# Gated matrix-memory cross-attention layer followed by a mixture-of-experts feed-forward

A Trainium2 kernel in raw Bass, and a series of changes to it. Each change is traced through the code, then its result is given.

The kernel runs as a series of blocks: normalisation with gate projections and scores, gate scans, the weighted sum over the context, a router, a shared expert, the routed experts and the final gather. Inside a block each engine runs its own stream over 128-row tiles, with one buffer per tile parity (`qkT[p]`, `qn[p]`, `vbd[p]`) and counting semaphores between the streams. `done(t)` is t + 3 and `freed(t)` is t + 1, because producers seed most semaphores with `DEPTH` = 2 so that the first use of each parity's buffer passes. In the weighted-sum block, groups of `CT` = 4 tiles share one buffer `hh`, which the vector engine fills and GpSimd adds into `x_all`, counted by `x_ready`. In the router block the scalar engine copies transposed tiles into `qkT[p]`, and SP stores them to `xT_dram`, counted by `xT_st[p]`.

## The inputs

The reference program's inputs, by name, type and shape:

~~~text
x: float32 [32, 64, 256]
ctx_2048: float32 [32, 64, 256]
g_xattn: float32 [1]
g_ffn: float32 [1]
L0_xattn_Wi: float32 [768, 16]
L0_xattn_bi: float32 [16]
L0_xattn_Wf: float32 [768, 16]
L0_xattn_bf: float32 [16]
L0_xattn_ln_scale: float32 [256]
L0_ffn_gate_w: float32 [60, 256]
L0_ffn_shared_gate_w: float32 [1, 256]
L0_ffn_w13: float32 [60, 352, 256]
L0_ffn_w2: float32 [60, 256, 176]
L0_ffn_se_gate_up_w: float32 [1408, 256]
L0_ffn_se_down_w: float32 [256, 704]
~~~

## The kernel

This version passes the check below. Parts that the changes do not touch are left out, as marked.

~~~python
import concourse.bass as bass
from concourse import mybir
from contextlib import ExitStack
def flamingo_layer(nc, x, ctx, w_i, b_i, w_f, b_f, ln_scale, g_x, g_f,
                   router_w, w13, w2, se_w13, se_w2, consts, out):
    fp32, bf16, i32, u32 = mybir.dt.float32, mybir.dt.bfloat16, mybir.dt.int32, mybir.dt.uint32
    ALU, ACT, AX = mybir.AluOpType, mybir.ActivationFunctionType, mybir.AxisListType
    P = 128
    N, E = x.shape
    S = 64
    T = N // P
    NH = w_i.shape[1]
    DH = E // NH
    KC = E // P
    TG = P // NH
    G = T // TG
    NG = 2 * NH
    VW = DH + 1
    PAD = S // 2
    CT = 4
    DEPTH = 2
    NEG = -3.0e38
    NR = router_w.shape[1]
    NE = NR - 1
    K4 = 4
    I2 = w13.shape[1] // KC
    I = I2 // 2
    IH = I // 2
    SUB = se_w13.shape[0] // P
    WB = 4
    NB = (N * K4 - NE) // P + NE
    NB += -NB % WB
    def done(t):
        return t + 1 + DEPTH
    def freed(t):
        return t + 1
    g_dram = nc.dram_tensor("g_dram", (2 * T, NH * S), fp32).ap()
    xT_dram = nc.dram_tensor("xT_dram", (T * P, E), fp32).ap()
    slot_x = nc.dram_tensor("slot_x", (NB * P, E), fp32).ap()
    slot_y = nc.dram_tensor("slot_y", (NB * P, E), fp32).ap()
    with ExitStack() as stack:
        def sb(name, shape, dt=fp32):
            return stack.enter_context(nc.sbuf_tensor(name, shape, dt))
        def sem(name):
            return stack.enter_context(nc.semaphore(name))
        bank = stack.enter_context(nc.psum_tensor("bank", [P, 8, 512], fp32))
# ... lines 47 to 51 left out
        HC = P // DH
# ... lines 53 to 56 left out
        fills, at = cst[:, at:at + T], at + T
        seq_mask, at = cst[:, at:at + 2], at + 2
        wi_sb = sb("wi_sb", [P, 3 * KC, NG])
        wctx = sb("wctx", [P, KC, NG])
# ... lines 61 to 81 left out
        dd = [sb(f"dd{b}", [P, NH * S]) for b in range(4)]
        vbd = [sb(f"vbd{p}", [P, NH // 2, 2, 2, VW]) for p in range(2)]
        half = sb("half", [P, CT * NH])
        h_all = sb("h_all", [P, T * NH * VW])
        hh = sb("hh", [P, CT * NH * DH])
        hq = sb("hq", [P, CT * NH * DH])
        hs = sb("hs", [P, 2, CT * NH])
        NZ = 31
        ZW = NB * E // NZ
        zeros = sb("zeros", [P, ZW])
        ones_b = sb("ones_b", [P, P], bf16)
        tri_b = sb("tri_b", [P, P], bf16)
        rw = sb("rw", [P, KC, NR])
        gf = sb("gf", [P, 1])
        used = {}
        def within(big, n, rows=P):
# ... lines 98 to 118 left out
        EP = 32
# ... lines 120 to 136 left out
        pool_step, dve_step, act_step, pe_step = sem("pool_step"), sem("dve_step"), sem("act_step"), sem("pe_step")
        zeros_ready, cleared, s_se, s_r = sem("zeros_ready"), sem("cleared"), sem("s_se"), sem("s_r")
        ctx_in = [sem(f"ctx_in{p}") for p in range(2)]
        rstd_in, rstd_sq = sem("rstd_in"), sem("rstd_sq")
# ... lines 141 to 153 left out
        with nc.Block() as block:
            @block.sync
            def _(sp):
                sp.dma_start(cst[:, :], consts).then_inc(s_c, 16)
                xr = x.rearrange("(t p) e -> p t e", p=P)
                cr = ctx.rearrange("(t p) e -> p t e", p=P)
                for h in range(4):
                    r = slice(h * T // 4, (h + 1) * T // 4)
                    c = slice(h * T * E // 4, (h + 1) * T * E // 4)
                    sp.dma_start(x_all[:, c].rearrange("p (t e) -> p t e", e=E), xr[:, r, :]).then_inc(s_x, 16)
                for h in range(4):
                    r = slice(h * T // 4, (h + 1) * T // 4)
                    c = slice(h * T * E // 4, (h + 1) * T * E // 4)
                    sp.dma_start(ctx_all[:, c].rearrange("p (t e) -> p t e", e=E), cr[:, r, :]).then_inc(s_w, 16)
                def load_ctx(t, p):
                    sp.wait_ge(tr_done, freed(t))
                    sp.dma_start(ct[p][:, :], ctx[bass.ds(t * P, P), :]).then_inc(ctx_in[p], 16)
                paired(sp, load_ctx)
            @block.gpsimd
            def _(pool):
                pool.memset(zeros[:, :], 0.0).then_inc(zeros_ready, 1)
                pool.memset(ones_b[:, :], 1.0)
                pool.memset(half[:, :], -0.5)
                pool.wait_ge(s_c, 16)
                for p in range(2):
                    for b in range(2):
                        pool.tensor_copy(vbd[p][:, :, b, :, DH], seq_mask[:, b:b + 1].unsqueeze(2).to_broadcast([P, NH // 2, 2]))
                pool.memset(scan[0][:, :, 0:PAD], NEG)
                pool.memset(scan[1][:, :, 0:PAD], NEG)
            @block.vector
            def _(dve):
# ... lines 185 to 195 left out
                var = mv[:, :].rearrange("p (t c) -> p t c", c=2)[:, :, 1]
                nc.vector.tensor_scalar(rstd[:, :], var, 1.0e-5, None, ALU.add).then_inc(rstd_in, 1)
                dve.wait_ge(rstd_sq, 1)
                after(dve, dve_step, nc.vector.reciprocal(rstd[:, :], rstd[:, :]))
                def norm(t, p):
                    dve.wait_ge(tr_done, freed(t))
                    nc.vector.tensor_scalar(qn[p][:, :], x_all[:, bass.ds(t * E, E)], mv[:, bass.ds(t * 2, 1)],
                                            rstd[:, bass.ds(t, 1)], ALU.subtract, ALU.mult).then_inc(qn_ready, 1)
                def spread(t, p):
                    dve.wait_ge(qkT_ready, done(t))
                    dve.wait_ge(scores_done, freed(t))
                    nc.vector.tensor_tensor(qbd[p][:, :, :, :],
                                            qkT[p][:, 0:KC, :].unsqueeze(2).to_broadcast([P, KC, HC, P]),
                                            head_mask.unsqueeze(1).unsqueeze(3).to_broadcast([P, KC, HC, P]),
                                            ALU.mult).then_inc(qbd_ready, 1)
                def step(t, p):
                    norm(t + 1, 1 - p)
                    spread(t, p)
                dve.wait_ge(s_c, 16)
                norm(0, 0)
                paired(dve, step, 0, T - 2)
                step(T - 2, 0)
                spread(T - 1, 1)
            @block.scalar
            def _(act):
                act.sem_inc(qkT_ready, DEPTH)
                act.sem_inc(gates_out, DEPTH)
                act.sem_inc(scores_out, DEPTH)
                act.dma_start(wi_sb[:, :, 0:NH], w_i.rearrange("(c p) h -> p c h", p=P)).then_inc(s_w, 16)
                act.dma_start(wi_sb[:, :, NH:NG], w_f.rearrange("(c p) h -> p c h", p=P)).then_inc(s_w, 16)
                act.dma_start(bias_bc[:, 0:NH], b_i.partition_broadcast(P)).then_inc(s_w, 16)
                act.dma_start(bias_bc[:, NH:NG], b_f.partition_broadcast(P)).then_inc(s_w, 16)
                act.dma_start(lnsc[:, :], ln_scale.partition_broadcast(P)).then_inc(s_w, 16)
                act.dma_start(gx[:, :], g_x.partition_broadcast(P)).then_inc(s_w, 16)
                act.dma_start(gf[:, :], g_f.partition_broadcast(P)).then_inc(s_r, 16)
                act.dma_start(rw[:, :, :], router_w.rearrange("(c p) n -> p c n", p=P)).then_inc(s_r, 16)
                act.wait_ge(rstd_in, 1)
                nc.scalar.activation(rstd[:, :], rstd[:, :], ACT.Sqrt).then_inc(rstd_sq, 1)
                def copy_qkT(t, p):
                    act.wait_ge(tr_done, done(t))
                    act.wait_ge(scores_done, freed(t))
                    nc.scalar.activation(qkT[p][:, :, :], bank[:, 4 + p, :].rearrange("p (c s) -> p c s", s=P),
                                         ACT.Copy).then_inc(qkT_ready, 1)
                def copy_out(t, p):
                    act.wait_ge(gates_done, done(t))
                    nc.scalar.activation(gates[:, bass.ds(t * NG, NG)], bank[:, 6 + p, 0:NG], ACT.Copy).then_inc(gates_out, 1)
                    act.wait_ge(scores_done, done(t))
                    dst = s_all[:, bass.ds(t * NH * S, NH * S)].rearrange("p (c m) -> p c m", c=KC)
                    nc.scalar.activation(dst, bank[:, 2 * p:2 * p + 2, :], ACT.Copy).then_inc(scores_out, 1)
                def step(t, p):
                    copy_qkT(t + 1, 1 - p)
                    copy_out(t, p)
                copy_qkT(0, 0)
                paired(act, step, 0, T - 2)
                step(T - 2, 0)
                copy_out(T - 1, 1)
# ... lines 252 to 298 left out
        with nc.Block() as block:
            @block.vector
            def _(dve):
                dve.wait_ge(s_w, 16 * 10)
                after(dve, dve_step, nc.vector.tensor_tensor(gates3, gates3, bias_bc[:, :].unsqueeze(1).to_broadcast([P, T, NG]), ALU.add))
                f = gates3[:, :, NH:NG]
                nc.vector.scalar_tensor_tensor(th(sc), f, -1.0, f, ALU.mult, ALU.min).then_inc(z_ready, 1)
                dve.wait_ge(l_ready, 1)
                nc.vector.scalar_tensor_tensor(th(lf[:, :]), f, 0.0, th(sc), ALU.min, ALU.subtract).then_inc(lf_ready, 1)
# ... lines 308 to 324 left out
            def _(act):
                act.wait_ge(z_ready, 1)
                after(act, act_step, nc.scalar.activation(sc, sc, ACT.Exp))
                nc.scalar.activation(sc, sc, ACT.Ln, bias=1.0).then_inc(l_ready, 1)
                act.wait_ge(m_ready, 1)
                nc.scalar.activation(m_all[:, :], m_all[:, :], ACT.Exp, scale=-1.0).then_inc(em_ready, 1)
                nc.scalar.activation(gx[:, :], gx[:, :], ACT.Tanh)
            @block.tensor
            def _(pe):
                pe.wait_ge(lf_ready, 1)
                nc.tensor.matmul(bank[:, 0, 0:T * NH], tri_seq, lf[:, :], start=True, stop=True).then_inc(f_done, 1)
                pe.wait_ge(a_ready, 1)
                for g in range(G):
                    ins = nc.tensor.transpose(bank[:, 1, g * P:(g + 1) * P], a_all[:, g * P:(g + 1) * P], ident)
                ins.then_inc(aT_done, 1)
                pe.wait_ge(g_ready, 1)
                for g in range(G):
                    ins = nc.tensor.transpose(bank[:, 2, g * P:(g + 1) * P], gcum[:, 2 * g:2 * g + 2, :].rearrange("p b s -> p (b s)"), ident)
                ins.then_inc(gT_done, 1)
            @block.sync
            def _(sp):
                sp.wait_ge(g_ready, 1)
                gd = g_dram.rearrange("(g t b) (h s) -> g b t h s", g=G, b=2, s=S)
                for g in range(G):
                    for b in range(2):
                        for t in range(TG):
                            sp.dma_start(gd[g, b, t, :, :], gcum[t * NH:(t + 1) * NH, 2 * g + b, :]).then_inc(g_out, 16)
                sp.wait_ge(g_out, 16 * 2 * T)
        gb_in = [sem(f"gb_in{p}") for p in range(2)]
        d_ready, dm_ready, e_ready, c_ready, vt_ready, h_done, h_out = (
            sem(n) for n in ("d_ready", "dm_ready", "e_ready", "c_ready", "vt_ready", "h_done", "h_out"))
        hc_ready, sq_ready, var_ready, rs_ready, hn_ready, x_ready = (
            sem(n) for n in ("hc_ready", "sq_ready", "var_ready", "rs_ready", "hn_ready", "x_ready"))
        lnsc_ready = sem("lnsc_ready")
        NCH = CT * NH
        NQ = T // CT
        DB = len(dd)
        hh3 = hh[:, :].rearrange("p (h d) -> p h d", d=DH)
        hq3 = hq[:, :].rearrange("p (h d) -> p h d", d=DH)
        r0, r1 = hs[:, 0, :], hs[:, 1, :]
        def hs3(v):
            return v.rearrange("p (h s) -> p h s", s=S)
        with nc.Block() as block:
            @block.sync
            def _(sp):
                clear = slot_x.rearrange("(p n) e -> p (n e)", p=P)
                def load_g(t, p):
                    sp.wait_ge(d_ready, freed(t))
                    for b in range(2):
                        sp.dma_start(gb[p][b * S:(b + 1) * S, :], g_dram[bass.ds(t * 2 + b, 1), :].to_broadcast([S, NH * S])).then_inc(gb_in[p], 16)
                with sp.Fori(0, T // 2) as it:
                    for p in range(2):
                        load_g(it * 2 + p, p)
                        sp.dma_start(clear[:, bass.ds((it * 2 + p) * ZW, ZW)], zeros[:, :]).then_inc(cleared, 16)
                for z in range(T, NZ):
                    sp.dma_start(clear[:, z * ZW:(z + 1) * ZW], zeros[:, :]).then_inc(cleared, 16)
            @block.gpsimd
            def _(pool):
                pool.sem_inc(d_ready, DEPTH)
                pool.sem_inc(vt_ready, DEPTH)
                def spread(t, p, d, rounds, first):
                    pool.wait_ge(gb_in[p], rounds * 32)
                    if not first:
                        pool.wait_ge(h_done, t - DB + 1 + DEPTH)
                    pool.tensor_tensor(hs3(dd[d][:, :]), a_all[:, bass.ds(t * NH, NH)].unsqueeze(2).to_broadcast([P, NH, S]),
                                       hs3(gb[p][:, :]), ALU.subtract).then_inc(d_ready, 1)
                    pool.wait_ge(h_done, freed(t))
                    for b in range(2):
                        ins = pool.tensor_tensor(vbd[p][:, :, b, :, 0:DH],
                                                 ctx_all[:, bass.ds(t * E, E)].rearrange("p (j h d) -> p j h d", h=2, d=DH),
                                                 seq_mask[:, b:b + 1].unsqueeze(2).unsqueeze(3).to_broadcast([P, NH // 2, 2, DH]), ALU.mult)
                    ins.then_inc(vt_ready, 1)
                def root(c):
                    pool.wait_ge(var_ready, c + 1)
                    pool.tensor_tensor(r1, r1, half[:, :], ALU.pow).then_inc(rs_ready, 1)
                def residual(c):
                    pool.wait_ge(hn_ready, c + 1)
                    pool.tensor_tensor(hh[:, :].rearrange("p (t e) -> p t e", e=E), hh[:, :].rearrange("p (t e) -> p t e", e=E),
                                       lnsc[:, :].unsqueeze(1).to_broadcast([P, CT, E]), ALU.mult).then_inc(pool_norm, 1)
                    pool.wait_ge(pool_norm, c + 1)
                    xs = x_all[:, bass.ds(c * (CT * E), CT * E)]
                    pool.tensor_tensor(xs, xs, hh[:, :], ALU.add).then_inc(x_ready, 1)
                def body(it, norm):
                    for u in range(CT):
                        spread(it * CT + u, u % 2, u, it * 2 + u // 2 + 1, not norm)
                        if norm and u == 2:
                            root(it - 1)
                        if norm and u == 3:
                            residual(it - 1)
                body(0, False)
                pool.wait_ge(lnsc_ready, 1)
                with pool.Fori(1, NQ) as it:
                    body(it, True)
                root(NQ - 1)
                residual(NQ - 1)
            @block.vector
            def _(dve):
                dve.sem_inc(dm_ready, DEPTH)
                dve.sem_inc(c_ready, DEPTH)
                nc.vector.tensor_scalar(lnsc[:, :], lnsc[:, :], gx[:, 0:1], None, ALU.mult).then_inc(lnsc_ready, 1)
                def clip(t, d):
                    dve.wait_ge(d_ready, done(t))
                    nc.vector.scalar_tensor_tensor(hs3(dd[d][:, :]), hs3(dd[d][:, :]), 0.0,
                                                   neg_mask.unsqueeze(1).to_broadcast([P, NH, S]), ALU.min, ALU.add).then_inc(dm_ready, 1)
                def weigh(t, d):
                    dve.wait_ge(e_ready, done(t))
                    nc.vector.tensor_tensor(dd[d][:, :], dd[d][:, :], s_all[:, bass.ds(t * NH * S, NH * S)], ALU.mult).then_inc(c_ready, 1)
                PER = 6
                def norm(c, part, n=[0]):
                    def link(ins):
                        n[0] += 1
                        ins.then_inc(dve_norm, 1)
                        dve.wait_ge(dve_norm, c * PER + n[0])
                    if part == 0:
                        n[0] = 0
                        h4 = h_all[:, bass.ds(c * (NCH * VW), NCH * VW)].rearrange("p (h d) -> p h d", d=VW)
                        dve.wait_ge(h_out, c * CT + CT + DEPTH)
                        link(nc.vector.scalar_tensor_tensor(r0, h4[:, :, DH], -1.0, h4[:, :, DH], ALU.mult, ALU.max))
                        link(nc.vector.tensor_tensor(r0, r0, m_all[:, bass.ds(c * NCH, NCH)], ALU.max))
                        link(nc.vector.tensor_scalar(r0, r0, 1.0e-6, None, ALU.add))
                        link(nc.vector.reciprocal(r0, r0))
                        dve.wait_ge(x_ready, c)
                        link(nc.vector.tensor_tensor(hh3, h4[:, :, 0:DH], r0.unsqueeze(2).to_broadcast([P, NCH, DH]), ALU.mult))
                        link(nc.vector.tensor_reduce(r1, hh3, AX.X, ALU.add))
                        nc.vector.scalar_tensor_tensor(hh3, r1.unsqueeze(2).to_broadcast([P, NCH, DH]), -1.0 / DH, hh3, ALU.mult, ALU.add).then_inc(hc_ready, 1)
                        assert n[0] == PER
                    if part == 1:
                        dve.wait_ge(sq_ready, c + 1)
                        nc.vector.tensor_reduce(r1, hq3, AX.X, ALU.add).then_inc(dve_sum, 1)
                        dve.wait_ge(dve_sum, c + 1)
                        nc.vector.tensor_scalar(r1, r1, 1.0 / DH, 1.0e-6, ALU.mult, ALU.add).then_inc(var_ready, 1)
                    if part == 2:
                        dve.wait_ge(rs_ready, c + 1)
                        nc.vector.tensor_tensor(hh3, hh3, r1.unsqueeze(2).to_broadcast([P, NCH, DH]), ALU.mult).then_inc(hn_ready, 1)
                def body(it, first, last):
                    for u in range(CT):
                        if not (last and u == CT - 1):
                            clip(it * CT + u + 1, (u + 1) % CT)
                        if not first:
                            norm(it - 1, u)
# ... lines 465 to 504 left out
            def _(pe):
                pe.sem_inc(h_done, DEPTH)
                with pe.Fori(0, NQ) as it:
                    for u in range(CT):
                        t, p = it * CT + u, u % 2
                        pe.wait_ge(c_ready, done(t))
                        pe.wait_ge(vt_ready, done(t))
                        pe.wait_ge(h_out, freed(t))
                        for j in range(NH // 2):
                            at = (j % 4) * 4 * VW
                            ins = nc.tensor.matmul(bank[:, 2 * p + j // 4, at:at + 4 * VW], dd[u][:, j * P:(j + 1) * P],
                                                   vbd[p][:, j, :, :, :].rearrange("p b h d -> p (b h d)"), start=True, stop=True)
                        ins.then_inc(h_done, 1)
        xn_ready, xT_done, xT_copied, lg_done, lg_out, xn_kept, r5_in, r5_sq = (
            sem(n) for n in ("xn_ready", "xT_done", "xT_copied", "lg_done", "lg_out", "xn_kept", "r5_in", "r5_sq"))
        xT_st = [sem(f"xT_st{p}") for p in range(2)]
        with nc.Block() as block:
            @block.vector
            def _(dve):
                dve.sem_inc(xn_ready, DEPTH)
                for t in range(T):
                    ins = nc.vector.bn_stats(out=stats[:, t, :], in_=x_all[:, t * E:(t + 1) * E])
                after(dve, dve_step, ins)
                for t in range(T):
                    ins = nc.vector.bn_aggr(out=mv[:, 2 * t:2 * t + 2], in_=stats[:, t, :])
                after(dve, dve_step, ins)
                var = mv[:, :].rearrange("p (t c) -> p t c", c=2)[:, :, 1]
                nc.vector.tensor_scalar(rstd[:, :], var, 1.0e-5, None, ALU.add).then_inc(r5_in, 1)
                nc.vector.tensor_copy(tri_b[:, :], tri_all)
                dve.wait_ge(r5_sq, 1)
                after(dve, dve_step, nc.vector.reciprocal(rstd[:, :], rstd[:, :]))
                def norm(t, p):
                    dve.wait_ge(xT_done, freed(t))
                    dve.wait_ge(xn_kept, freed(t))
                    nc.vector.tensor_scalar(qn[p][:, :], x_all[:, bass.ds(t * E, E)], mv[:, bass.ds(t * 2, 1)],
                                            rstd[:, bass.ds(t, 1)], ALU.subtract, ALU.mult).then_inc(xn_ready, 1)
                paired(dve, norm)
            @block.gpsimd
            def _(pool):
                pool.sem_inc(xn_kept, DEPTH)
                def keep(t, p):
                    pool.wait_ge(xn_ready, done(t))
                    pool.tensor_copy(xn_all[:, bass.ds(t * E, E)], qn[p][:, :]).then_inc(xn_kept, 1)
                paired(pool, keep)
            @block.scalar
            def _(act):
                act.sem_inc(xT_copied, DEPTH)
                act.sem_inc(lg_out, DEPTH)
                act.dma_start(se13[:, :, :], se_w13.rearrange("(j p) n -> p j n", p=P)).then_inc(s_se, 16)
                act.dma_start(se2[:, :, :], se_w2.rearrange("(j p) n -> p j n", p=IH)).then_inc(s_se, 16)
                act.wait_ge(r5_in, 1)
                nc.scalar.activation(rstd[:, :], rstd[:, :], ACT.Sqrt).then_inc(r5_sq, 1)
                with act.Fori(0, T // 2) as it:
                    for p in range(2):
                        t = it * 2 + p
                        act.wait_ge(xT_done, done(t))
                        act.wait_ge(lg_done, freed(t))
                        act.wait_ge(xT_st[p], it * 16)
                        nc.scalar.activation(qkT[p][:, 0:KC, :], bank[:, 4 + p, 0:E].rearrange("p (c s) -> p c s", s=P),
                                             ACT.Copy).then_inc(xT_copied, 1)
                        act.wait_ge(lg_done, done(t))
                        nc.scalar.activation(lg_all[:, bass.ds(t * NR, NR)], bank[:, 6 + p, 0:NR], ACT.Copy).then_inc(lg_out, 1)
            @block.sync
            def _(sp):
                with sp.Fori(0, T // 2) as it:
                    for p in range(2):
                        t = it * 2 + p
                        sp.wait_ge(xT_copied, done(t))
                        sp.dma_start(xT_dram[bass.ds(t * P, P), :], qkT[p][:, 0:KC, :].rearrange("p c s -> p (c s)")).then_inc(xT_st[p], 16)
            @block.tensor
            def _(pe):
                pe.sem_inc(xT_done, DEPTH)
                pe.sem_inc(lg_done, DEPTH)
                pe.wait_ge(s_r, 32)
                def transposes(t, p):
                    pe.wait_ge(xn_ready, done(t))
                    pe.wait_ge(xT_copied, freed(t))
                    for c in range(KC):
                        ins = nc.tensor.transpose(bank[:, 4 + p, c * P:(c + 1) * P], qn[p][:, c * P:(c + 1) * P], ident)
                    ins.then_inc(xT_done, 1)
                def logits(t, p):
                    pe.wait_ge(xT_copied, done(t))
                    pe.wait_ge(lg_out, freed(t))
                    for c in range(KC):
                        ins = nc.tensor.matmul(bank[:, 6 + p, 0:NR], qkT[p][:, c, :], rw[:, c, :], start=(c == 0), stop=(c == KC - 1))
                    ins.then_inc(lg_done, 1)
                def step(t, p):
                    transposes(t + 1, 1 - p)
                    logits(t, p)
                transposes(0, 0)
                paired(pe, step, 0, T - 2)
                step(T - 2, 0)
                logits(T - 1, 1)
# ... lines 598 to 601 left out
        HB = T // 2
        with nc.Block() as block:
            @block.vector
            def _(dve):
# ... lines 606 to 612 left out
                step(ins)
                nc.vector.tensor_tensor(tn(prob), lg[:, :, 0:NE], top[:, :, 0].unsqueeze(2).to_broadcast([P, T, NE]), ALU.subtract)
                step(nc.vector.tensor_copy(topf[:, :, :], topi[:, :, 0:K4]))
                nc.vector.tensor_copy(sgate[:, :], lg[:, :, NE])
                nc.vector.tensor_tensor(tn(wk[:, :], K4), top[:, :, 0:K4], top[:, :, 0].unsqueeze(2).to_broadcast([P, T, K4]), ALU.subtract).then_inc(e_in, 1)
                for k in range(K4):
                    ins = nc.vector.tensor_tensor(tn(oh[k]), iota_e.unsqueeze(1).to_broadcast([P, T, NE]),
                                                  topf[:, :, k].unsqueeze(2).to_broadcast([P, T, NE]), ALU.is_equal)
                ins.then_inc(oh_ready, 1)
                dve.wait_ge(e_out, 1)
                step(nc.vector.tensor_reduce(zsum[:, :], tn(prob), AX.X, ALU.add))
                nc.vector.tensor_scalar(sgate[:, :], sgate[:, :], 1.0, None, ALU.add)
                step(nc.vector.reciprocal(zsum[:, :], zsum[:, :]))
                nc.vector.tensor_scalar(zsum[:, :], zsum[:, :], gf[:, 0:1], None, ALU.mult)
                step(nc.vector.reciprocal(sgate[:, :], sgate[:, :]))
                nc.vector.tensor_scalar(sgate[:, :], sgate[:, :], gf[:, 0:1], None, ALU.mult)
                step(nc.vector.tensor_tensor(tn(wk[:, :], K4), tn(wk[:, :], K4), zsum[:, :].unsqueeze(2).to_broadcast([P, T, K4]), ALU.mult))
                dve.wait_ge(rank_done, 1)
                pad = 8 * NE
# ... lines 632 to 645 left out
                step(nc.vector.tensor_tensor(cnt[:, :], cnt[:, :], tex[:, (T - 1) * NE:T * NE], ALU.add))
                step(nc.vector.tensor_tensor(cmp[:, :, :], cnt[:, :].unsqueeze(2).to_broadcast([P, NE, T]),
                                             fills.unsqueeze(1).to_broadcast([P, NE, T]), ALU.is_gt))
                step(nc.vector.tensor_reduce(nblk[:, :], cmp[:, :, :], AX.X, ALU.add))
                step(nc.vector.tensor_copy(ecum[0][:, EP:], nblk[:, :]))
# ... lines 651 to 655 left out
                nc.vector.tensor_tensor(nblk[:, :], ends, nblk[:, :], ALU.subtract)
                step(nc.vector.tensor_scalar(cmp[:, :, 0], ends, iota_p, None, ALU.is_le))
                step(nc.vector.tensor_reduce(eob[:, :], cmp[:, :, 0], AX.X, ALU.add))
                nc.vector.tensor_scalar(eob[:, :], eob[:, :], float(NE - 1), None, ALU.min).then_inc(eob_ready, 1)
                step(nc.vector.tensor_scalar(nblk[:, :], nblk[:, :], float(P), None, ALU.mult))
                step(nc.vector.tensor_tensor(tn(pos), tn(tex), nblk[:, :].unsqueeze(1).to_broadcast([P, T, NE]), ALU.add))
                for b in range(2):
                    r = slice(b * HB * NE, (b + 1) * HB * NE)
                    ins = nc.vector.tensor_tensor(pos[:, r], pos[:, r], bank[:, b, 0:HB * NE], ALU.add)
                step(ins)
                for kk in range(K4):
                    step(nc.vector.tensor_tensor(prob, pos, oh[kk], ALU.mult))
                    step(nc.vector.tensor_reduce(slotf[:, :, kk], tn(prob), AX.X, ALU.add))
                nc.vector.tensor_copy(tn(slotu[:, :], K4), slotf[:, :, :]).then_inc(slots_ready, 1)
# ... lines 670 to 672 left out
            def _(act):
                act.wait_ge(e_in, 1)
                nc.scalar.activation(prob, prob, ACT.Exp)
                nc.scalar.activation(wk[:, :], wk[:, :], ACT.Exp)
                nc.scalar.activation(sgate[:, :], sgate[:, :], ACT.Exp, scale=-1.0)
                nc.scalar.activation(gf[:, :], gf[:, :], ACT.Tanh).then_inc(e_out, 1)
            @block.tensor
            def _(pe):
                pe.wait_ge(oh_ready, 1)
                for b in range(2):
                    for k, lhs in enumerate((tri_b, ones_b)):
                        for q in range(K4):
                            ins = nc.tensor.matmul(bank[:, 2 * k + b, 0:HB * NE], lhs[:, :], oh[q][:, b * HB * NE:(b + 1) * HB * NE],
                                                   start=(q == 0), stop=(q == K4 - 1))
                ins.then_inc(rank_done, 1)
                pe.wait_ge(eob_ready, 1)
                nc.tensor.matmul(bank[0:1, 4, 0:P], eob[:, 0:1], ident, start=True, stop=True).then_inc(eobT_done, 1)
# ... lines 690 to 707 left out
        NS = SUB * T
        with nc.Block() as block:
            @block.gpsimd
            def _(pool):
                pool.wait_ge(cleared, 16 * NZ)
                pool.wait_ge(slots_ready, 1)
                for t in range(T):
                    for k in range(K4):
                        c = t * K4 + k
                        pool.indirect_dma_start(slot_x[:, :], bass.IndirectOffsetOnAxis(slotu[:, c:c + 1], 0),
                                                xn_all[:, t * E:(t + 1) * E], None).then_inc(scattered, 16)
                pool.wait_ge(scattered, 16 * T * K4)
            @block.sync
            def _(sp):
                def load(t, p):
                    sp.dma_start(xT[p][:, :, :].rearrange("p c s -> p (c s)"), xT_dram[bass.ds(t * P, P), :]).then_inc(xs_in[p], 16)
                load(0, 0)
                load(1, 1)
                with sp.Fori(1, T // 2) as it:
                    for p in range(2):
                        sp.wait_ge(sgu_done, (it - 1) * (2 * SUB) + p * SUB + SUB + DEPTH)
                        load(it * 2 + p, p)
            @block.tensor
            def _(pe):
                pe.sem_inc(sgu_done, DEPTH)
                pe.sem_inc(shT_done, DEPTH)
                pe.sem_inc(sy_done, DEPTH)
                pe.wait_ge(s_se, 32)
                def pe_up(s, j, rounds):
                    if j % SUB == 0:
                        pe.wait_ge(xs_in[j // SUB], rounds * 16)
                    pe.wait_ge(sh_ready, freed(s))
                    up(s, j % 2, xT[j // SUB], se13[:, j % SUB, :], 0).then_inc(sgu_done, 1)
                def pe_turn(s, j):
                    pe.wait_ge(sh_ready, done(s))
                    pe.wait_ge(shT_ready, freed(s))
                    turn(j % 2).then_inc(shT_done, 1)
                def pe_down(s, t, j):
                    if j % SUB == 0:
                        pe.wait_ge(sy_out, freed(t))
                    pe.wait_ge(shT_ready, done(s))
                    ins = down(j % 2, 6 + j // SUB, se2[:, j % SUB, :], 0, j % SUB == 0, j % SUB == SUB - 1)
                    ins.then_inc(sy_done, 1)
                R = 2 * SUB
                def body(it, lag):
                    for j in range(R):
# ... lines 754 to 767 left out
            def _(act):
                act.sem_inc(ssg_ready, DEPTH)
                act.sem_inc(shT_ready, DEPTH)
                def silu(s, p):
                    act.wait_ge(sgu_done, done(s))
                    act.wait_ge(sh_ready, freed(s))
                    nc.scalar.activation(sg[p][:, :], bank[:, p, 0:I], ACT.Silu).then_inc(ssg_ready, 1)
                def copy_hT(s, p):
                    act.wait_ge(shT_done, done(s))
                    act.wait_ge(sy_done, freed(s))
                    nc.scalar.activation(hT[p][:, :, :], bank[0:IH, 4 + p, 0:2 * P].rearrange("p (c s) -> p c s", s=P),
                                         ACT.Copy).then_inc(shT_ready, 1)
                def step(s, p):
                    silu(s + 1, 1 - p)
                    copy_hT(s, p)
                silu(0, 0)
                paired(act, step, 0, NS - 2)
                step(NS - 2, 0)
                copy_hT(NS - 1, 1)
            @block.vector
            def _(dve):
                dve.sem_inc(sh_ready, DEPTH)
                dve.sem_inc(sy_out, DEPTH)
                def mul(s, p):
                    dve.wait_ge(ssg_ready, done(s))
                    dve.wait_ge(shT_done, freed(s))
                    nc.vector.tensor_tensor(hb[p][:, :], sg[p][:, :], bank[:, p, I:I2], ALU.mult).then_inc(sh_ready, 1)
                def keep(t, p):
                    dve.wait_ge(sy_done, done(t * SUB + SUB - 1))
                    xs = x_all[:, bass.ds(t * E, E)]
                    nc.vector.scalar_tensor_tensor(xs, bank[:, 6 + p, 0:E], sgate[:, bass.ds(t, 1)], xs, ALU.mult, ALU.add).then_inc(sy_out, 1)
                def tile(t, p, lag):
                    for j in range(SUB):
                        mul(t * SUB + j, j % 2)
                        if j == 2 and lag:
                            keep(t - 1, 1 - p)
                tile(0, 0, False)
                tile(1, 1, True)
                with dve.Fori(1, T // 2) as it:
                    for p in range(2):
                        tile(it * 2 + p, p, True)
                keep(T - 1, 1)
# ... lines 810 to 815 left out
        with nc.Block() as block:
            @block.sync
            def _(sp):
                def load(i, b, again):
                    e = sp.value_load(eob_row[0:1, bass.ds(i, 1)], min_val=0, max_val=NE - 1)
                    if again:
                        sp.wait_ge(bx_done, i - WB + 1 + DEPTH)
                    sp.dma_start(xg[b][:, :], slot_x[bass.ds(i * P, P), :]).then_inc(r_in[b], 16)
                    if again:
                        sp.wait_ge(bgu_done, i - WB + 1 + DEPTH)
                    sp.dma_start(wa[b][:, :], w13[bass.ds(e * P, P), :]).then_inc(w_in[b], 16)
                for b in range(WB):
                    load(b, b, False)
                with sp.Fori(1, NB // WB) as it:
                    for b in range(WB):
                        load(it * WB + b, b, True)
            @block.gpsimd
            def _(pool):
                def load(i, b):
                    e = pool.value_load(eob_row[0:1, bass.ds(i, 1)], min_val=0, max_val=NE - 1)
                    pool.dma_start(wb[b][:, :], w2[bass.ds(e * IH, IH), :]).then_inc(v_in[b], 16)
                def store(i, b):
                    pool.wait_ge(by_ready, done(i))
                    pool.dma_start(slot_y[bass.ds(i * P, P), :], yb[b][:, :]).then_inc(y_st[b], 16)
                for b in range(WB):
                    load(b, b)
                with pool.Fori(1, NB // WB) as it:
                    for b in range(WB):
                        pool.wait_ge(by_done, (it - 1) * WB + b + 1 + DEPTH)
                        load(it * WB + b, b)
                        store((it - 1) * WB + b, b)
                for b in range(WB):
                    store(NB - WB + b, b)
                for b in range(WB):
                    pool.wait_ge(y_st[b], 16 * (NB // WB))
# ... lines 851 to 895 left out
            def _(act):
# ... lines 897 to 908 left out
                def copy_y(i, b, rounds):
                    act.wait_ge(by_done, done(i))
                    if rounds is not None:
                        act.wait_ge(y_st[b], rounds * 16)
                    nc.scalar.activation(yb[b][:, :], bank[:, 6 + b % 2, 0:E], ACT.Copy).then_inc(by_ready, 1)
                def body(it, lag, again):
                    for b in range(WB):
# ... lines 916 to 919 left out
                        if lag or b >= 2:
                            rounds = (it if b >= 2 else it - 1) if again or b >= 2 and lag else None
                            copy_y(i - 2, (b - 2) % WB, rounds)
                body(0, False, False)
# ... lines 924 to 930 left out
            def _(dve):
                dve.sem_inc(bx_ready, DEPTH)
                dve.sem_inc(bh_ready, DEPTH)
                def copy_x(i, b):
                    dve.wait_ge(bx_done, done(i))
                    dve.wait_ge(bgu_done, freed(i))
                    nc.vector.tensor_copy(xT[b % 2][:, :, :], bank[:, 2 + b % 2, 0:E].rearrange("p (c s) -> p c s", s=P)).then_inc(bx_ready, 1)
                def mul(i, b):
                    dve.wait_ge(bsg_ready, done(i))
                    dve.wait_ge(bhT_done, freed(i))
                    nc.vector.tensor_tensor(hb[b % 2][:, :], sg[b % 2][:, :], bank[:, b % 2, I:I2], ALU.mult).then_inc(bh_ready, 1)
                def step(i, p):
                    copy_x(i + 1, 1 - p)
                    mul(i, p)
                copy_x(0, 0)
                paired(dve, step, 0, NB - 2)
                step(NB - 2, 0)
                mul(NB - 1, 1)
        YB = 8
# ... lines 950 to 952 left out
        with nc.Block() as block:
            @block.gpsimd
            def _(pool):
                for c in range(T * K4):
                    if c >= YB:
                        pool.wait_ge(added, c - YB + 1)
                    pool.indirect_dma_start(yg[c % YB], None, slot_y[:, :],
                                            bass.IndirectOffsetOnAxis(slotu[:, c:c + 1], 0)).then_inc(yg_in[c % YB], 16)
            @block.vector
            def _(dve):
                for c in range(T * K4):
                    t = c // K4
                    dve.wait_ge(yg_in[c % YB], 16 * (c // YB + 1))
                    if c:
                        dve.wait_ge(added, c)
                    xs = x_all[:, t * E:(t + 1) * E]
                    nc.vector.scalar_tensor_tensor(xs, yg[c % YB], wk[:, c:c + 1], xs, ALU.mult, ALU.add).then_inc(added, 1)
            @block.sync
            def _(sp):
                for t in range(T):
                    sp.wait_ge(added, K4 * (t + 1))
                    sp.dma_start(out[t * P:(t + 1) * P, :], x_all[:, t * E:(t + 1) * E]).then_inc(s_out, 16)
                sp.wait_ge(s_out, 16 * T)
def kernel(x, ctx_2048, g_xattn, g_ffn, L0_xattn_Wi, L0_xattn_bi, L0_xattn_Wf, L0_xattn_bf, L0_xattn_ln_scale,
# ... lines 977 to 980 left out
    P, S, DH = 128, 64, 16
    row, col = np.arange(P)[:, None], np.arange(P)[None, :]
    same = row // S == col // S
    consts = np.concatenate([
        row == col,
        (row <= col) & same,
        row < col,
        (row // DH == np.arange(P // DH)[None, :]) * DH ** -0.5,
        np.where(row % S > np.arange(S)[None, :], -1.0e30, 0.0),
        np.arange(L0_ffn_w2.shape[0])[None, :] + 0 * row,
        row,
        P * np.arange(x.size // x.shape[-1] // P)[None, :] + 0 * row,
        row // S == np.arange(P // S)[None, :],
    ], axis=1).astype(np.float32)
    def swapped(a):
# ... lines 996 to 1002 left out
    I = L0_ffn_w2.shape[2]
    se_gu = L0_ffn_se_gate_up_w.reshape(2, -1, I, L0_ffn_se_gate_up_w.shape[1])
    se_d = L0_ffn_se_down_w
    arrays = {
        "x": np.ascontiguousarray(x).reshape(-1, x.shape[-1]),
        "ctx": np.ascontiguousarray(ctx_2048).reshape(-1, x.shape[-1]),
        "w_i": L0_xattn_Wi, "b_i": L0_xattn_bi, "w_f": L0_xattn_Wf, "b_f": L0_xattn_bf,
        "ln_scale": L0_xattn_ln_scale, "g_x": g_xattn, "g_f": g_ffn,
        "router_w": np.concatenate([swapped(L0_ffn_gate_w), swapped(L0_ffn_shared_gate_w)], axis=1),
        "w13": width_first(L0_ffn_w13), "w2": inner_first(L0_ffn_w2),
# ... lines 1013 to 1018 left out
    aps = {k: nc.dram_tensor(f"in_{k}", v.shape, mybir.dt.from_np(v.dtype), kind="ExternalInput").ap() for k, v in arrays.items()}
    out = nc.dram_tensor("out_0", arrays["x"].shape, mybir.dt.float32, kind="ExternalOutput").ap()
# ... lines 1021 to 1024 left out
~~~

## The check

Each version is built for the chip and then run in the instruction-level simulator with its race detector on. The run must end, and the outputs must be finite and agree with the reference within bounds. A version can fail by a data race (a PSUM bank conflict among them), a semaphore race, a deadlock, NaN or inf, wrong values, a read of memory that it has not written, or a refusal by the build. The simulator fills memory that was never written with NaN and refuses most reads of bytes that still belong to an earlier tile.

## Change 1, to the kernel above

~~~diff
--- before.py
+++ after.py
@@ -550,6 +550,8 @@
             def _(act):
                 act.sem_inc(xT_copied, DEPTH)
                 act.sem_inc(lg_out, DEPTH)
+                for p in range(2):
+                    act.sem_inc(xT_st[p], 16)
                 act.dma_start(se13[:, :, :], se_w13.rearrange("(j p) n -> p j n", p=P)).then_inc(s_se, 16)
                 act.dma_start(se2[:, :, :], se_w2.rearrange("(j p) n -> p j n", p=IH)).then_inc(s_se, 16)
                 act.wait_ge(r5_in, 1)
@@ -559,7 +561,7 @@
                         t = it * 2 + p
                         act.wait_ge(xT_done, done(t))
                         act.wait_ge(lg_done, freed(t))
-                        act.wait_ge(xT_st[p], it * 16)
+                        act.wait_ge(xT_st[p], it * 16 + 16)
                         nc.scalar.activation(qkT[p][:, 0:KC, :], bank[:, 4 + p, 0:E].rearrange("p (c s) -> p c s", s=P),
                                              ACT.Copy).then_inc(xT_copied, 1)
                         act.wait_ge(lg_done, done(t))
~~~

The change has the scalar engine add 16 to each `xT_st[p]` at the start of its router-stage stream and raises the wait before the copy into `qkT[p]` by the same 16. Two things are to be checked: whether the engine's increment and the store DMAs' increments can share `xT_st[p]` without a semaphore race, and whether every wait on `xT_st[p]` still implies the stores it needs.

`act.sem_inc(xT_st[p], 16)` stands near the head of the scalar engine's stream in the router block, ahead of every copy into `qkT[p]` in that block. The store of tile t waits for `xT_copied` at `done(t)` = t + 3. Of that count 2 is a seed and each finished copy adds 1, so the store needs the copies of tiles 0 to t. In trip 0 the copy waits for 16 on `xT_st[p]`, and no store on that semaphore starts before this copy ends. Only the seed can meet the wait, so the seed always precedes the DMAs' increments.

In trip `it` the copy reuses a buffer that the stores of trips 0 to `it` - 1 have read. They add 16 each, so seed and stores together make `it * 16 + 16`, the awaited value. In trip 1 that is 32: the seed and all 16 increments of the first store. The next store of the same parity needs this copy first. At most one store per semaphore is therefore in flight, and no later DMA can fill the count. `qkT[p]` is overwritten only after its previous tile has landed.

Verdict: it passes the check.

Result: the version passed the check.

## Change 2, on top of change 1

~~~diff
--- before.py
+++ after.py
@@ -382,6 +382,7 @@
             def _(pool):
                 pool.sem_inc(d_ready, DEPTH)
                 pool.sem_inc(vt_ready, DEPTH)
+                pool.sem_inc(x_ready, 1)
                 def spread(t, p, d, rounds, first):
                     pool.wait_ge(gb_in[p], rounds * 32)
                     if not first:
@@ -443,7 +444,7 @@
                         link(nc.vector.tensor_tensor(r0, r0, m_all[:, bass.ds(c * NCH, NCH)], ALU.max))
                         link(nc.vector.tensor_scalar(r0, r0, 1.0e-6, None, ALU.add))
                         link(nc.vector.reciprocal(r0, r0))
-                        dve.wait_ge(x_ready, c)
+                        dve.wait_ge(x_ready, c + 1)
                         link(nc.vector.tensor_tensor(hh3, h4[:, :, 0:DH], r0.unsqueeze(2).to_broadcast([P, NCH, DH]), ALU.mult))
                         link(nc.vector.tensor_reduce(r1, hh3, AX.X, ALU.add))
                         nc.vector.scalar_tensor_tensor(hh3, r1.unsqueeze(2).to_broadcast([P, NCH, DH]), -1.0 / DH, hh3, ALU.mult, ALU.add).then_inc(hc_ready, 1)
~~~

The change has GpSimd add 1 to `x_ready` before its first tile and raises the wait in the vector engine's `norm`, part 0, from `c` to `c + 1`. Two things are to be checked: whether that wait still holds the write of `hh` until `residual(c - 1)` has read it, and whether the seed of `x_ready` is ordered with the increments from `residual`.

`residual(c)` ends with the add of `hh` into `x_all`, and its `.then_inc(x_ready, 1)` fires when that instruction has completed on all eight cores. With the seed, `x_ready` is 1 + c once residuals 0 to c - 1 are finished. `norm(c, 0)` waits for `c + 1` directly before it writes `hh3`. `residual(c)` cannot supply a count, since it waits for `hn_ready` at c + 1, which `norm(c, 2)` raises later in the vector engine's stream. So the wait stands for the seed and all c earlier residuals: at c = 1 it is 2, the seed and `residual(0)`.

`pool.sem_inc(x_ready, 1)` precedes `body(0, False)` on GpSimd, while `residual(0)` is issued in trip 1 of its loop and needs `norm(0, 2)`. The wait for 1 in `norm(0, 0)` comes before that, so only the seed can meet it, and it does so without any residual. For later c, the last part of `norm` that `residual(c - 1)` needs is `norm(c - 1, 2)`, which precedes `norm(c, 0)`. The increments have one order and no wait closes a circle.

Verdict: it passes the check.

Result: the version passed the check.

## Change 3, on top of change 1

~~~diff
--- before.py
+++ after.py
@@ -382,6 +382,7 @@
             def _(pool):
                 pool.sem_inc(d_ready, DEPTH)
                 pool.sem_inc(vt_ready, DEPTH)
+                pool.sem_inc(x_ready, 1)
                 def spread(t, p, d, rounds, first):
                     pool.wait_ge(gb_in[p], rounds * 32)
                     if not first:
~~~

The change has GpSimd add 1 to `x_ready` before its first tile and leaves the vector engine's wait in `norm`, part 0, at `c`. Two things are to be checked: whether the extra increment leaves `x_ready` free of a semaphore race, and whether `residual(c - 1)` has finished with `hh` before `norm(c, 0)` writes it again.

The seed and the increments from `residual` all come from GpSimd's stream. `pool.sem_inc(x_ready, 1)` precedes `body(0, False)`, and `residual(0)` follows in trip 1 behind `hn_ready`. The counts 1, 2, 3 therefore arrive in one fixed order, and `x_ready` has no semaphore race.

Count c is now reached by the seed and residuals 0 to c - 2. For c below `NQ - 1` another wait still orders `hh`: `norm(c, 0)` follows a `clip` in the vector engine's trip c + 1, whose `d_ready` count comes from a `spread` that GpSimd issues after `residual(c - 1)`, and each of its cores works in order.

At c = `NQ - 1` no further tile is clipped. The `h_out` wait reaches back, through the tensor engine's `vt_ready` wait, to `spread(T - 1)`, and in GpSimd's step u = 3 that `spread` stands ahead of `residual(NQ - 2)`. `x_ready` at `NQ - 1` is the seed plus residuals 0 to `NQ - 3`. The vector engine writes `hh3` while the add in `residual(NQ - 2)` can still be reading `hh`.

Verdict: it fails with a data race.

Result: the version failed with a data race.

~~~text
RaceCondition: Single-core race (core 0)
WRITE(hh) without proper synchronization with prior op READ(hh) which is Pool instruction #71, but this WRITE is only synchronized with Pool instructions through #69.
Prior Instruction I-732 :  PL TensorTensor out=[dt.float32@x_all_set:R[Pool_tmp_739][[4096, 128], [1, 1024]]] in=[dt.float32@x_all_set:R[Pool_tmp_739][[4096, 128], [1, 1024]], dt.float32@hh_set:[[1024, 128], [1, 1024]]] op=AluOpType.add  update:S[x_ready]++1
Current Instruction I-947 : DVE TensorTensor wait:S[x_ready]>=3 out=[dt.float32@hh_set:[[1024, 128], [1, 1024]]] in=[dt.float32@h_all_set+3264:[[4352, 128], [17, 64], [1, 16]], dt.float32@hs_set:[[128, 128], [1, 64], [0, 16]]] op=AluOpType.mult  update:S[dve_norm]++1
~~~

## Change 4, on top of change 2

~~~diff
--- before.py
+++ after.py
@@ -562,7 +562,7 @@
                         t = it * 2 + p
                         act.wait_ge(xT_done, done(t))
                         act.wait_ge(lg_done, freed(t))
-                        act.wait_ge(xT_st[p], it * 16 + 16)
+                        act.wait_ge(xT_st[p], it * 16)
                         nc.scalar.activation(qkT[p][:, 0:KC, :], bank[:, 4 + p, 0:E].rearrange("p (c s) -> p c s", s=P),
                                              ACT.Copy).then_inc(xT_copied, 1)
                         act.wait_ge(lg_done, done(t))
~~~

The change lowers the scalar engine's wait on `xT_st[p]` from `it * 16 + 16` to `it * 16`, while the initial `act.sem_inc(xT_st[p], 16)` stays. Two things are to be checked: whether the previous store from `qkT[p]` has landed before the activation rewrites `qkT[p]`, and whether `xT_dram` receives each tile's own data before the shared expert's `load` reads it.

`xT_st[0]` starts at 16 from `act.sem_inc(xT_st[p], 16)`, and the store of tile 0 raises it to 32. In the version it starts from, the wait `it * 16 + 16` counted the seed and `it` stores; `it * 16` counts one store fewer. In trip 1 the wait is for 16, which holds before any store has been issued. The copy of tile 2 also waits for `xT_done` at 5 and `lg_done` at 3. These report the transposes of tile 2 and the logits of tile 0, both from the tensor engine. `logits` and the store each read `qkT[0]` after `xT_copied` reaches 3, and no line ties the end of one to the other. The activation of tile 2 can write `qkT[0]` with the store's read still open.

The store's source is `qkT[p][:, 0:KC, :]`, and its 16 DMA engines read it independently after issue. Those that read after the overwrite put columns of tile 2 into the rows of tile 0 in `xT_dram`. The shared expert's `load` then fetches these rows, but the damage is done at the copy in trip 1.

Verdict: it fails with a data race.

Result: the version failed with a data race.

~~~text
RaceCondition: Single-core race (core 0)
WRITE(qkT0) without proper synchronization with prior op READ(qkT0) that updates xT_st0 to 32, but this WRITE only waited on xT_st0 >= 0. The prior op is SDMA packets on HWDGE queue of SP (qSPDynamicHW) engines 0,1,2,3,4,5,6,7,8,9,10,11,12,13,14,15 (#120 on engine 0).
Prior Instruction I-1466 :  SP DMACopy out=[dt.float32@xT_dram_set:R[SP_tmp_1464][[256, 128], [1, 256]], R64[SP_bcreg1_lo:SP_bcreg1_hi]] in=[dt.float32@qkT0_set:[[512, 128], [1, 256]], R64[SP_bcreg1_lo:SP_bcreg1_hi]] queue=qSPDynamicHW mode=Copy oob_is_err=True cce_op=AluOpType.bypass single_packet=False ant_dge_precooked=True  update:S[xT_st0]+=16
[cut]
~~~

## Change 5, to the kernel above

~~~diff
--- before.py
+++ after.py
@@ -390,9 +390,9 @@
                                        hs3(gb[p][:, :]), ALU.subtract).then_inc(d_ready, 1)
                     pool.wait_ge(h_done, freed(t))
                     for b in range(2):
-                        ins = pool.tensor_tensor(vbd[p][:, :, b, :, 0:DH],
+                        ins = pool.tensor_scalar(vbd[p][:, :, b, :, 0:DH],
                                                  ctx_all[:, bass.ds(t * E, E)].rearrange("p (j h d) -> p j h d", h=2, d=DH),
-                                                 seq_mask[:, b:b + 1].unsqueeze(2).unsqueeze(3).to_broadcast([P, NH // 2, 2, DH]), ALU.mult)
+                                                 seq_mask[:, b:b + 1], None, ALU.mult)
                     ins.then_inc(vt_ready, 1)
                 def root(c):
                     pool.wait_ge(var_ready, c + 1)
~~~

The change replaces GpSimd's `tensor_tensor` multiply by a broadcast `seq_mask` with a `tensor_scalar` that takes `seq_mask[:, b:b + 1]` as a per-partition scalar. Two things are to be checked: whether `tensor_scalar` accepts the strided `vbd[p]` output with the rearranged `ctx_all` input and pairs their elements as before, and whether each partition is multiplied by its own `seq_mask` value.

The output `vbd[p][:, :, b, :, 0:DH]` has dims [P, NH // 2, 2, DH]. With `VW` = 17 its free steps are 68, 17 and 1. The input, `ctx_all` viewed as `p j h d`, has the same dims with steps 32, 16 and 1. Each operand is a partition dim and three step/count pairs, inside the 4-D layout that the Trainium skill's page "SBUF — State Buffer" gives. Both are walked in the order j, h, d, so element (j, h, d) of the tile meets its own slot. Column `DH`, filled once in the first block, stays outside `0:DH`.

`seq_mask[:, b:b + 1]` is a [P, 1] fp32 operand, one value per partition, and the arguments follow the printed form `gx[:, 0:1], None, ALU.mult`. Column b is `row // S == b`: 1.0 on partitions 64b to 64b + 63 and 0.0 elsewhere. The broadcast operand had step 0 on every free dim and so held that same value per partition. Each core multiplies its 16 partitions by their own values. `vt_ready` still rises on the second instruction, b = 1, and every core finishes b = 0 first.

Verdict: it passes the check.

Result: the version passed the check.
